# A change to a kernel

A Trainium2 kernel in raw Bass. Each change is traced through the code before it is run; then its result is given, and at the end why.

## The inputs

The reference program's inputs, by name, type and shape:

~~~text
L0_attn_a_x: float32 [16, 256, 128]
L0_attn_a_w_in: float32 [384, 128]
L0_attn_a_b_in: float32 [384]
L0_attn_a_w_out: float32 [128, 128]
L0_attn_a_b_out: float32 [128]
L0_attn_b_W_x: float32 [128, 96]
L0_attn_b_W_dt: float32 [64, 128]
L0_attn_b_b_dt: float32 [128]
L0_attn_b_A_log: float32 [128, 16]
L0_attn_b_D: float32 [128]
L0_attn_b_W_out: float32 [128, 128]
L0_attn_b_b_out: float32 [128]
L0_ffn_gate_w: float32 [128, 8]
L0_ffn_w1: float32 [8, 128, 512]
L0_ffn_w2: float32 [8, 512, 128]
~~~

## The kernel

This version passes the check below. Parts that the changes do not touch are left out, as marked.

~~~python
from contextlib import ExitStack
import concourse.bass as bass
from concourse import mybir
P = 128
F32 = mybir.dt.float32
F32R = mybir.dt.float32r
U32 = mybir.dt.uint32
I32 = mybir.dt.int32
ALU = mybir.AluOpType
ACT = mybir.ActivationFunctionType
AX = mybir.AxisListType
LN_EPS = 1e-5
SCAN_EPS = 1e-12
class Progress:
    def __init__(self, sem, events):
        self.sem, self.events, self.told = sem, events, 0
    def at(self, event, b):
        return self.sem, b * len(self.events) + (self.events.index(event) + 1)
    def done(self, event):
        assert self.events[self.told % len(self.events)] == event, (event, self.events[self.told % len(self.events)])
        self.told += 1
        return self.sem, 1
class Runs:
    def __init__(self, sem, events):
        self.sem, self.events, self.told = sem, events, 0
        self.flat = [(r, e) for r, names in enumerate(events) for e in names]
    def at(self, event, r):
        return self.sem, self.flat.index((r, event)) + 1
    def done(self, event, r):
        assert self.flat[self.told] == (r, event), (self.flat[self.told], r, event)
        self.told += 1
        return self.sem, 1
class Parts:
    def __init__(self, *parts):
        self.parts = parts
    def of(self, event):
        return next(p for p in self.parts if event in p.events)
    def at(self, event, b):
        return self.of(event).at(event, b)
    def done(self, event):
        return self.of(event).done(event)
def moe_hybrid_kernel(nc, x, wqkT, wvT, b_qk, b_v, woT, b_o, W_x, W_dt, b_dt, A_logT, D_skip, W_out, b_out2,
                      gate_w, w1, w2, out):
    NSEQ, L, D = x.shape
    T = L // P
    H = 16
    DH = D // H
    E, _, FF = w1.shape
    FC = FF // P
    R = W_dt.shape[0]
    N = A_logT.shape[0] // D
    SCALE = float(DH) ** -0.5
    assert D == P and T == 2 and FC == 4 and E == 8 and N == 16
# ... lines 54 to 60 stand in the diff
    def slots_of(ly, g):
        return GROUPS[ly][g] * T * K
    def blocks_of(ly, g):
        return (slots_of(ly, g) * P - E) // P + E
    def late(b):
        return b >= LATE
    def last_of_group(ly, b):
        g, q = group_of[ly][b]
        return q == GROUPS[ly][g] - 1
    RUNS = [(1, 0), (1, 1), (1, 2), (1, 3), (2, 0), (2, 1), (2, 2), (2, 3), (2, 4)]
    NBS = [blocks_of(*run) for run in RUNS]
    FIRST = [sum(NBS[:r]) for r in range(len(RUNS))]
    NSLOTS = [slots_of(*run) for run in RUNS]
# ... lines 74 to 79 stand in the diff
    CONSTS = 6 + 2 * E + NB + 1 + 2 * len(SEGS) + 3
    HG = 4
    LOW_COPY = (2, 1)
    CHUNKS = T * N * D // 512
    x_v = x.rearrange("b (c p) d -> b p c d", p=P)
    out_v = out.rearrange("b (c p) d -> b p c d", p=P)
    ctx = ExitStack()
    with ctx:
        def sb(name, shape, dt=F32):
            return ctx.enter_context(nc.sbuf_tensor(name, shape, dt))
        def bank(name):
            return ctx.enter_context(nc.psum_tensor(name, [P, 512], F32))
        def sem(name):
            return ctx.enter_context(nc.semaphore(name))
        ident = sb("ident", [P, P])
        upto = sb("upto", [P, P])
        seg = {n: sb(f"seg{n}", [P, E, n]) for n in SEGS}
        thr = sb("thr", [P, E])
        iotab = sb("iotab", [P, NB])
        after = sb("after", [P, P])
        ones = sb("ones", [P, P])
        iota8 = sb("iota8", [P, E])
        tick = sb("tick", [P, 3])
        copy_rows = sb("copy_rows", [P, 4])
        ln_eps = sb("ln_eps", [P, 1])
        scan_eps = sb("scan_eps", [P, 1])
        wqk_s = sb("wqk_s", [P, HG, 2, P])
# ... lines 107 to 120 left out
        X = sb("X", [P, NSEQ, T, P])
# ... lines 122 to 155 left out
        p_lv = sb("p_lv", [P, T])
        p_rs = sb("p_rs", [P, T])
        xnT = {1: sb("p_xnT", [P, L]), 2: sb("q_xnT", [P, L])}
        q_st = sb("q_st", [P, T, 6])
        q_mv = sb("q_mv", [P, T, 2])
        q_lv = sb("q_lv", [P, T])
        q_rs = sb("q_rs", [P, T])
        xnb, top, topi, eb, gbuf, pos, tw = ({} for _ in range(7))
        for ly in (1, 2):
            xnb[ly] = sb(f"xnb{ly}", [P, 2, GT[ly], P])
            top[ly] = sb(f"top{ly}", [P, GT[ly], 8])
            topi[ly] = sb(f"topi{ly}", [P, GT[ly], 8], U32)
            eb[ly] = sb(f"eb{ly}", [P, len(GROUPS[ly]), NB], I32)
            gbuf[ly] = sb(f"gbuf{ly}", [P, 2, T, K, P])
            pos[ly] = sb(f"pos{ly}", [P, len(GROUPS[ly]), GT[ly] * K], U32)
            tw[ly] = sb(f"tw{ly}", [P, len(GROUPS[ly]), GT[ly], K])
        tdiff = sb("tdiff", [P, GTM, K])
        texp = sb("texp", [P, GTM, K])
        tsum = sb("tsum", [P, GTM])
        trec = sb("trec", [P, GTM])
        hot_b = sb("hot", [P, E * GTM * K])
        inc_b = sb("inc", [P, E * GTM * K])
        rk_b = sb("rk", [P, E * GTM * K])
        gt = sb("gt", [P, E, E])
        nb = sb("nb", [P, E])
        iend = sb("iend", [P, E])
        ist = sb("ist", [P, E])
# ... lines 183 to 197 stand in the diff
        ma = bank("mix_bank")
        mp = bank("prep_bank")
        w_attn, w_scan, w_gate = (sem(f"w_{n}") for n in ("attn", "scan", "gate"))
        w_cat = sem("w_cat")
        w_ring = [sem(f"w_ring{n}") for n in range(WR)]
        c_pool, c_dve, c_act = sem("const_pool"), sem("const_dve"), sem("const_act")
# ... lines 204 to 210 stand in the diff
        rounds = range(ROUNDS)
        GROUP_HALVES = range(1, 1 + HG)
        V_HALF = 5
        GATHER_HALVES = range(10, 14)
        ROUND_HALF = 3
        def round_of(half, later=0):
            return half - ROUND_HALF - later
        def round_bank(b, r):
            return r % 4 if b < SCAN_FIRST else r % 2
        attn_dve = Parts(Progress(sem("attn_ln_dve"), ["st0", "stats0", "stats1", "xn0", "xn"]),
                         Progress(sem("attn_qk_dve"), [f"qk{g}" for g in range(HG)] + ["v"]),
                         Progress(sem("attn_max_dve"), [f"max{r}" for r in rounds]),
                         Progress(sem("attn_sum_dve"), ["rz", "attsum", "o"]),
                         Progress(sem("attn_out_dve"), ["x1"]))
        attn_act = Parts(Progress(sem("attn_ln_act"), ["ln", "rstd"]),
                         Progress(sem("attn_qk_act"), ["xnT"] + [f"qk{g}" for g in range(HG)]),
                         Progress(sem("attn_exp_act"), [f"exp{r}" for r in rounds]),
                         Progress(sem("attn_out_act"), ["oT"]))
        attn_pe = Parts(Progress(sem("attn_qk_pe"), ["xnT"] + [f"qk{g}" for g in range(HG)] + ["v"]),
                        Progress(sem("attn_score_pe"), [f"score{r}" for r in rounds]),
                        Progress(sem("attn_out_pe"), ["oT", "out"]))
        attn_pool = Progress(sem("attn_pool"), ["xb"])
        chunks = range(CHUNKS)
        scan_dve = Parts(Progress(sem("scan_dve"), ["st0", "stats0", "stats1", "u0", "u", "dpre", "dneg", "delta", "du"]),
                         Progress(sem("scan_in_dve"), [f"P{k}" for k in chunks]),
                         Progress(sem("scan_out_dve"), [f"X{k}" for k in chunks]),
                         Progress(sem("scan_add_dve"), ["x3"]))
# ... lines 238 to 242 left out
                        Progress(sem("scan_sum_pe"), [f"S{k}" for k in chunks]),
                        Progress(sem("scan_out_pe"), ["yT", "out"]))
        late_pe = Progress(sem("late_pe"), [f"Y{k}" for k in chunks] + ["out"])
        late_act = Progress(sem("late_act"), ["yT"])
        scan_pool = Parts(Progress(sem("scan_pool"), ["uD", "xb"]),
                          Progress(sem("scan_arg_pool"), [f"arg{k}" for k in chunks]),
                          Progress(sem("scan_add_pool"), ["add1", "add2", "add3", "half0", "y0", "add5", "add6", "add7", "half1", "y1", "yD"]))
        ROUTE = ["diff", "hot", "sum", "rec", "w", "inc", "gt", "nb", "iend", "ist", "a1", "a2", "a3", "a4", "posf", "pos", "le", "cnt", "eb"]
        prep_dve, prep_act, prep_pe, route_dve, route_act, route_pe, comb_dve = ({} for _ in range(7))
        for ly in (1, 2):
            prep_dve[ly] = Parts(Progress(sem(f"prep{ly}_dve"), ["st0", "stats0", "stats1", "xn0", "xn"]),
                                 Progress(sem(f"prep{ly}_top_dve"), ["top0", "top1", "topi"]))
            prep_act[ly] = Parts(Progress(sem(f"prep{ly}_act"), ["ln", "rstd"]), Progress(sem(f"prep{ly}_xnT_act"), ["xnT"]))
            prep_pe[ly] = Progress(sem(f"prep{ly}_pe"), ["xnT", "lg"])
            route_dve[ly] = Progress(sem(f"route{ly}_dve"), ROUTE)
            route_act[ly] = Progress(sem(f"route{ly}_act"), ["texp"])
            route_pe[ly] = Progress(sem(f"route{ly}_pe"), ["cnt"])
            comb_dve[ly] = Progress(sem(f"comb{ly}_dve"), ["k0", "x"])
        def pair(r, j):
            return range(max(2 * j, 0), min(2 * j + 2, NBS[r]))
        PAIRS = [-(-n // 2) for n in NBS]
        run_pe = Runs(sem("run_pe"), [[e for j in range(PAIRS[r] + 1) for e in [f"dn{b}" for b in pair(r, j - 1)]
                                       + [f"T{b}" for b in pair(r, j)] + [f"up{b}" for b in pair(r, j)]] for r in range(len(RUNS))])
        run_act = Runs(sem("run_act"), [[f"h{b}" for b in range(n)] for n in NBS])
        run_dve = Runs(sem("run_dve"), [[e for j in range(PAIRS[r] + 1) for e in [f"o{b}" for b in pair(r, j - 1)]
                                         + [f"xT{b}" for b in pair(r, j)]] for r in range(len(RUNS))])
        def block_at(n):
            r = max(r for r in range(len(RUNS)) if FIRST[r] <= n)
# ... lines 271 to 293 stand in the diff
        def routed(n):
            return [(ly, group_of[ly][b][0]) for ly, b in [(1, tail_a.get(n))] + [(2, b) for b, _ in prepared(n)]
                    if b is not None and last_of_group(ly, b)]
        def last_prepared(n):
            return (prepared(n) or [(None, 0)])[-1][0]
        def run_events(n, half):
            events = []
            for r, run in enumerate(RUNS):
                p, h, halves = RUN_FIRST[run]
                k = (n - p) * HALVES + half - h
                steps = 2 * PAIRS[r] + 1
                events += [(r, s // 2, s % 2) for s in range(steps) if s * (halves - 1) // (steps - 1) == k]
            return events
        def turns(n, half):
            return [(r, j) for r, j, up in run_events(n, half) if not up]
        def ups(n, half):
            return [(r, j) for r, j, up in run_events(n, half) if up]
        assert all(len(run_events(n, half)) <= 1 for n in range(PHASES) for half in range(HALVES))
        def scatter_of(n):
            return routed(n - 1)
        def has(b):
            return not isinstance(b, int) or 0 <= b < NSEQ
        def wait_latest(eng, *uses):
            for progress, event, b in uses:
                if has(b):
                    eng.wait_ge(*progress.at(event, b))
                    return
        def run(phase):
            for n in range(PHASES):
                phase(n)
        bank_users = [[(b, r) for b in range(NSEQ) for r in rounds if round_bank(b, r) == n] for n in range(4)]
        def user_before(b, r):
            users = bank_users[round_bank(b, r)]
            i = users.index((b, r))
            return users[i - 1] if i else None
        def qk_bank(g):
            return (ma, mp)[g % 2]
        def by_expert(t, ly, g):
            return t[:, 0:E * slots_of(ly, g)].rearrange("p (e j) -> p e j", e=E)
        def exp_slot(k):
            return rings[:, k % SLOTS]
        def rec_slot(k):
            return rings[:, SLOTS + k]
        def quarter(k):
            return k // 4, slice((k % 4) * 512, (k % 4 + 1) * 512), range((k % 4) * 4, (k % 4) * 4 + 4)
        block = ctx.enter_context(nc.Block())
        @block.sync
        def _(sp):
            def load_block_weights(r, b):
                ly = RUNS[r][0]
                n = FIRST[r] + b
                if n >= WR:
                    before, at = block_at(n - WR)
                    sp.wait_ge(*run_pe.at(f"dn{at}", before))
                e = sp.value_load(eb[ly][0:1, RUNS[r][1], b:b + 1], min_val=0, max_val=E - 1)
                sp.dma_start(wring[:, n % WR].rearrange("p a f -> p (a f)"),
                             wcat[bass.ds(e, 1)].rearrange("o p f -> p (o f)")).then_inc(w_ring[n % WR], 16)
# ... lines 351 to 360 stand in the diff
                n = min(4, NBS[r] - 4 * j)
                sp.dma_start(yg[ly, g].rearrange("(b p) d -> p b d", p=P)[:, 4 * j:4 * j + n],
                             eos[:, j % 2, 0:n * P].rearrange("p (b d) -> p b d", d=P)).then_inc(s_yg[j % 2], 16)
            sp.dma_start(X[:, 0], x_v[0]).then_inc(s_xin[0], 16)
            for dst, src in ((wqk_s, wqkT), (wv_s, wvT), (bqk_s, b_qk), (wo_s, woT)):
                sp.dma_start(dst[:], src).then_inc(w_attn, 16)
            for dst, src in ((bv_s, b_v), (bo_s, b_o)):
                sp.dma_start(dst[:], src.partition_broadcast(P)).then_inc(w_attn, 16)
            sp.dma_start(gate_s[:], gate_w).then_inc(w_gate, 16)
            for b in range(1, NSEQ):
                sp.dma_start(X[:, b], x_v[b]).then_inc(s_xin[b], 16)
            for e in range(E):
                sp.dma_start(wcat[e][:, 0:FF], w1[e]).then_inc(w_cat, 16)
# ... lines 374 to 394 stand in the diff
        @block.gpsimd
        def _(pool):
            for dst, src in ((wx_s, W_x), (wdt_s, W_dt), (wout_s, W_out)):
                pool.dma_start(dst[:], src).then_inc(w_scan, 16)
            for dst, src in ((bdt_s, b_dt), (Abc, A_logT), (D_s, D_skip), (bout_s, b_out2)):
                pool.dma_start(dst[:], src.partition_broadcast(P)).then_inc(w_scan, 16)
            pool.memset(ident[:], 0.0).then_inc(c_pool, 1)
            pool.memset(upto[:], 1.0).then_inc(c_pool, 1)
            pool.memset(after[:], 1.0).then_inc(c_pool, 1)
            pool.memset(ones[:], 1.0).then_inc(c_pool, 1)
            for e in range(E):
                pool.memset(iota8[:, e:e + 1], float(e)).then_inc(c_pool, 1)
                pool.memset(thr[:, e:e + 1], float(P * e)).then_inc(c_pool, 1)
            for b in range(NB):
                pool.memset(iotab[:, b:b + 1], float(b)).then_inc(c_pool, 1)
            for n in SEGS:
                pool.memset(seg[n][:, :, 0:1], 0.0).then_inc(c_pool, 1)
                pool.memset(seg[n][:, :, 1:], 1.0).then_inc(c_pool, 1)
            pool.memset(stage[:], 0.0).then_inc(c_pool, 1)
            pool.memset(ln_eps[:], LN_EPS).then_inc(c_pool, 1)
            pool.memset(scan_eps[:], SCAN_EPS).then_inc(c_pool, 1)
            pool.wait_ge(c_pool, CONSTS - 3)
            pool.affine_select(out=ident[:], in_=ident[:], compare_op=ALU.not_equal, fill=1.0, base=0,
                               pattern=[[-1, P]], channel_multiplier=1).then_inc(c_pool, 1)
            pool.affine_select(out=upto[:], in_=upto[:], compare_op=ALU.is_ge, fill=0.0, base=0,
                               pattern=[[1, P]], channel_multiplier=-1).then_inc(c_pool, 1)
            pool.affine_select(out=after[:], in_=after[:], compare_op=ALU.is_gt, fill=0.0, base=0,
# ... lines 422 to 448 left out
                    pool.tensor_tensor(ysum[:], rec_slot(k - 1), rec_slot(k), ALU.add).then_inc(*scan_pool.done(f"add{k}"))
                    return
                pool.wait_ge(*scan_pool.at(f"add{k - 1}", b))
                pool.tensor_tensor(ysum[:], ysum[:], rec_slot(k), ALU.add).then_inc(*scan_pool.done(f"add{k}"))
                if k % 4 == 3:
                    pool.wait_ge(*scan_pool.at(f"add{k}", b))
                    pool.tensor_tensor(ysum[:, 0:2 * D], ysum[:, 0:2 * D], ysum[:, 2 * D:4 * D],
                                       ALU.add).then_inc(*scan_pool.done(f"half{c}"))
                    pool.wait_ge(*scan_pool.at(f"half{c}", b))
                    wait_latest(pool, (scan_pe, "yT", b - 2))
                    pool.tensor_tensor(y_b[:, b % 2, c], ysum[:, 0:D], ysum[:, D:2 * D], ALU.add).then_inc(*scan_pool.done(f"y{c}"))
            def scan_rest(b):
                pool.wait_ge(*scan_dve.at("u", b))
                if late(b - 2):
                    pool.wait_ge(*late_pe.at("Y7", b - 2 - LATE))
                else:
                    wait_latest(pool, (scan_pool, "yD", b - 2))
                pool.tensor_tensor(uD_b[:, b % 2], u_s[:], D_s[:].unsqueeze(1).broadcast_to([P, T, P]),
                                   ALU.mult).then_inc(*scan_pool.done("uD"))
                pool.tensor_tensor(X[:, b], X[:, b], bout_s[:].unsqueeze(1).broadcast_to([P, T, P]),
                                   ALU.add).then_inc(*scan_pool.done("xb"))
            def scan_skip(b):
                pool.wait_ge(*scan_pool.at("y1", b))
                y = y_b[:, b % 2]
                pool.tensor_tensor(y, y, uD_b[:, b % 2], ALU.add).then_inc(*scan_pool.done("yD"))
            def scatter_rows(ly, g, n):
# ... lines 475 to 486 stand in the diff
                r = RUNS.index((ly, g))
                if m == 0:
                    for n in range(2):
                        pool.wait_ge(s_yg[n], all_stored(r, n))
                    wait_latest(pool, (comb_dve[ly], "x", b - 2))
                c, k = m // K, m % K
                n = (q * T + c) * K + k
                pool.indirect_dma_start(gbuf[ly][:, b % 2, c, k], None, yg[ly, g],
                                        bass.IndirectOffsetOnAxis(ap=pos[ly][:, g, n:n + 1], axis=0)).then_inc(s_g[ly, b % 2], 16)
            def phase(n):
                a, c, cm, ct, cn = (m.get(p) for m, p in ((head, n), (front, n), (middle, n), (tail_s, n), (front, n + 1)))
                if n == 0:
                    pool.wait_ge(c_act, 1)
                    pool.tensor_scalar(Abc[:], Abc[:], -1.0, None, ALU.mult).then_inc(c_pool, 1)
                    pool.wait_ge(c_pool, CONSTS + 1)
                for half in range(HALVES):
                    if half == 0 and a is not None:
                        attn_residual(a)
                    if half % 2 == 0 and half >= 2 and cm is not None:
                        pool.wait_ge(*scan_dve.at(f"P{half // 2 - 1}", cm))
                    if half % 2 == 0 and half // 2 + 1 < CHUNKS and cm is not None:
                        scan_exponents(cm, half // 2 + 1)
                    if half == 14 and c is not None:
                        scan_exponents(c, 0)
                    if half == 0 and ct is not None:
                        pool.wait_ge(*scan_dve.at(f"P{CHUNKS - 1}", ct))
                    if half == 0 and ct is not None and not late(ct):
# ... lines 514 to 523 left out
                    for ly, g in scatter_of(n):
                        total = slots_of(ly, g)
                        spread = HALVES if cm is not None else 1
# ... lines 527 to 530 left out
                    for m in range(T * K):
                        for b in final_at(n, half, m):
                            gather_rows(2, b, m)
            run(phase)
        @block.scalar
        def _(act):
# ... lines 537 to 546 left out
            def attn_qk(b, g):
# ... lines 548 to 551 left out
                for n in range(2):
                    last = act.activation(qk[:, g, n, :], qk_bank(g)[:, n * L:(n + 1) * L], ACT.Identity, bias=bqk_m[:, g, n:n + 1],
                                          scale=copy_rows[:, LOW_COPY[n]:LOW_COPY[n] + 1])
                last.then_inc(*attn_act.done(f"qk{g}"))
            def attn_exp(b, r):
                act.wait_ge(*attn_dve.at(f"max{r}", b))
                s = sc[round_bank(b, r)]
                for c in range(T):
                    last = act.activation(s[:, c * L:(c + 1) * L], s[:, c * L:(c + 1) * L], ACT.Exp, bias=nmx_b[:, b % 2, c, r:r + 1],
                                          accum_out=Z_b[:, b % 2, c, r:r + 1])
                last.then_inc(*attn_act.done(f"exp{r}"))
# ... lines 563 to 606 left out
            def route_exp(ly, g):
                act.wait_ge(*route_dve[ly].at("diff", g))
                n = GROUPS[ly][g] * T
                act.activation(texp[:, 0:n], tdiff[:, 0:n], ACT.Exp).then_inc(*route_act[ly].done("texp"))
            def hidden(r, b):
                act.wait_ge(*run_pe.at(f"up{b}", r))
                act.activation(hid[:, b % 2], hb[b % 2][:], ACT.Relu).then_inc(*run_act.done(f"h{b}", r))
# ... lines 614 to 620 left out
            def phase(n):
                a, at, c, cm, ct = (m.get(n) for m in (head, tail_a, front, middle, tail_s))
                for half in range(HALVES):
# ... lines 624 to 637 left out
                    for b, later in prepared(n):
                        if half == 8 + later:
# ... lines 640 to 671 left out
                    if at is not None and round_of(half, 1) + HALVES in rounds:
                        attn_exp(at, round_of(half, 1) + HALVES)
# ... lines 674 to 679 left out
            run(phase)
        @block.vector
        def _(dve):
            dve.wait_ge(c_pool, CONSTS)
            dve.tensor_reduce(copy_rows[:], ident[:].rearrange("p (j r d) -> p r j d", j=HG, d=DH), AX.XY,
# ... lines 685 to 710 left out
            def attn_qk(b, g):
                dve.wait_ge(*attn_act.at(f"qk{g}", b))
                for n in range(2):
                    last = dve.scalar_tensor_tensor(out=qk[:, g, n, :], in0=qk_bank(g)[:, n * L:(n + 1) * L],
                                                    scalar=bqk_s[:, g, n:n + 1], in1=qk[:, g, n, :].bitcast(F32), op0=ALU.add,
                                                    op1=ALU.subtract)
                last.then_inc(*attn_dve.done(f"qk{g}"))
# ... lines 718 to 759 left out
            def scan_inputs(b, k):
                c, _, states = quarter(k)
                bc, du = bc_b[:, b % 2], du_b[:, b % 2]
                dve.wait_ge(*scan_act.at(f"L{k}", b))
                if k == 0:
                    dve.wait_ge(*scan_dve.at("du", b))
                    wait_latest(dve, (scan_pe, f"S{CHUNKS - 1}", b - 1))
                for n in states:
                    e = exp_slot(k)[:, (n % 4) * D:(n % 4 + 1) * D]
                    last = dve.scalar_tensor_tensor(out=Pw[:, c, n * D:(n + 1) * D], in0=e, scalar=bc[:, c, n:n + 1], in1=du[:, c, :], op0=ALU.mult, op1=ALU.mult)
                last.then_inc(*scan_dve.done(f"P{k}"))
            def scan_weigh(b, k):
                c, _, states = quarter(k)
                bc = bc_b[:, b % 2]
                dve.wait_ge(*scan_pe.at(f"S{k}", b))
                dve.wait_ge(*scan_act.at(f"r{k}", b))
                for n in states:
                    s = slice((n % 4) * D, (n % 4 + 1) * D)
                    last = dve.scalar_tensor_tensor(out=rec_slot(k)[:, s], in0=sc[2 + k % 2][:, s], scalar=bc[:, c, N + n:N + n + 1],
                                                    in1=rec_slot(k)[:, s], op0=ALU.mult, op1=ALU.mult)
                last.then_inc(*scan_dve.done(f"X{k}"))
            def scan_add(b):
                dve.wait_ge(*(late_pe.at("out", b - LATE) if late(b) else scan_pe.at("out", b)))
                dve.wait_ge(*scan_pool.at("xb", b))
                o = late_bank[b % 2][:, L:L + T * P] if late(b) else ma[:, 0:T * P]
                dve.tensor_tensor(X[:, b], o.rearrange("p (c d) -> p c d", c=T), X[:, b],
                                  ALU.add).then_inc(*scan_dve.done("x3"))
            def prep_stats(ly, b):
                dve.wait_ge(*(attn_dve.at("x1", b) if ly == 1 else scan_dve.at("x3", b)))
                stats(prep_dve[ly], b, *((p_st, p_mv) if ly == 1 else (q_st, q_mv)))
            def prep_norm(ly, b):
                g, q = group_of[ly][b]
                if q == 0 and g >= 2:
                    dve.wait_ge(s_scat, rows_scattered(RUNS.index((ly, g - 2))))
                normalise(prep_dve[ly], prep_act[ly], b, *((p_mv, p_rs) if ly == 1 else (q_mv, q_rs)), xnb[ly][:, g % 2, q * T:(q + 1) * T], ("xn0", "xn"))
            def prep_top(ly, b):
                pr, q = prep_dve[ly], group_of[ly][b][1]
                dve.wait_ge(*prep_pe[ly].at("lg", b))
                dve.memset(tick[:, 1:2], 0.0)
                for c in range(T):
                    dve.max(top[ly][:, q * T + c, :], mp[:, L + c * E:L + (c + 1) * E]).then_inc(*pr.done(f"top{c}"))
                dve.wait_ge(*pr.at("top1", b))
                dve.memset(tick[:, 2:3], 0.0)
                for c in range(T):
                    last = dve.max_index(topi[ly][:, q * T + c, :], top[ly][:, q * T + c, :], mp[:, L + c * E:L + (c + 1) * E])
                last.then_inc(*pr.done("topi"))
            def route_hot(ly, g):
                ro = route_dve[ly]
                dve.wait_ge(*prep_dve[ly].at("topi", sum(GROUPS[ly][:g + 1]) - 1))
                n = GROUPS[ly][g] * T
                dve.tensor_tensor(tdiff[:, 0:n], top[ly][:, 0:n, 0:K], top[ly][:, 0:n, 0:1].broadcast_to([P, n, K]),
                                  ALU.subtract).then_inc(*ro.done("diff"))
                dve.tensor_tensor(by_expert(hot_b, ly, g).rearrange("p e (c k) -> p e c k", k=K),
                                  topi[ly][:, 0:n, 0:K].unsqueeze(1).broadcast_to([P, E, n, K]),
                                  iota8[:].unsqueeze(2).unsqueeze(3).broadcast_to([P, E, n, K]), ALU.is_equal).then_inc(*ro.done("hot"))
            def route_weights(ly, g):
                ro = route_dve[ly]
                dve.wait_ge(*route_act[ly].at("texp", g))
                n = GROUPS[ly][g] * T
                dve.tensor_reduce(tsum[:, 0:n], texp[:, 0:n], AX.X, ALU.add).then_inc(*ro.done("sum"))
                dve.wait_ge(*ro.at("sum", g))
                dve.reciprocal(trec[:, 0:n], tsum[:, 0:n]).then_inc(*ro.done("rec"))
                dve.wait_ge(*ro.at("rec", g))
                dve.tensor_tensor(tw[ly][:, g, 0:n], texp[:, 0:n], trec[:, 0:n].unsqueeze(2).broadcast_to([P, n, K]),
# ... lines 824 to 848 left out
            def route_rows(ly, g):
# ... lines 850 to 857 left out
                dve.tensor_scalar(pos[ly][:, g, 0:w], posf[:, 0:w], -1.0, None, ALU.add).then_inc(*ro.done("pos"))
                dve.tensor_tensor(le[:], iend[:].unsqueeze(1).broadcast_to([P, NB, E]), iotab[:].unsqueeze(2).broadcast_to([P, NB, E]),
# ... lines 860 to 864 left out
            def combine(ly, b):
                cd, (g, q) = comb_dve[ly], group_of[ly][b]
                dve.wait_ge(s_g[ly, b % 2], 16 * T * K * (b // 2 + 1))
                dve.wait_ge(*(attn_dve.at("x1", b) if ly == 1 else scan_dve.at("x3", b)))
                for k in range(K):
                    if k:
                        dve.wait_ge(*cd.at("k0", b))
                    for c in range(T):
                        last = dve.scalar_tensor_tensor(out=X[:, b, c], in0=gbuf[ly][:, b % 2, c, k], scalar=tw[ly][:, g, q * T + c, k:k + 1],
                                                        in1=X[:, b, c], op0=ALU.mult, op1=ALU.add)
                    last.then_inc(*cd.done("k0" if k == 0 else "x"))
            def block_xT(r, b):
                dve.wait_ge(*run_pe.at(f"T{b}", r))
                dve.tensor_copy(xT[:, b % 2], hb[b % 2][:, 0:P]).then_inc(*run_dve.done(f"xT{b}", r))
            def block_out(r, b):
                j = b // 4
                dve.wait_ge(*run_pe.at(f"dn{b}", r))
# ... lines 882 to 884 left out
                dve.tensor_copy(eos[:, j % 2, o:o + P], hb[b % 2][:, 0:P]).then_inc(*run_dve.done(f"o{b}", r))
# ... lines 886 to 893 left out
            def phase(n):
                a, at, c, cm, ct = (m.get(n) for m in (head, tail_a, front, middle, tail_s))
                for half in range(HALVES):
# ... lines 897 to 924 left out
                    for b, later in prepared(n):
                        if half == (12 if later else 9):
# ... lines 927 to 955 left out
                    if at is not None and round_of(half) + HALVES in rounds:
                        attn_max(at, round_of(half) + HALVES)
# ... lines 958 to 960 left out
            run(phase)
        @block.tensor
        def _(pe):
# ... lines 964 to 968 left out
            def transposes(dst, src, progress, event):
                for c in range(T):
                    last = pe.transpose(dst[:, c * P:(c + 1) * P], src[:, c, :], ident[:])
                last.then_inc(*progress.done(event))
# ... lines 973 to 990 left out
            def token_products(dst, srcT, w, progress, event):
                for c in range(T):
                    last = pe.matmul(dst[:, c * P:(c + 1) * P], srcT[:, c * P:(c + 1) * P], w[:], start=True, stop=True)
                last.then_inc(*progress.done(event))
# ... lines 995 to 998 left out
            def attn_qk(n, b, g):
# ... lines 1000 to 1005 left out
                for w in range(2):
                    last = pe.matmul(qk_bank(g)[:, w * L:(w + 1) * L], wqk_s[:, g, w, :], a_xnT[:], start=True, stop=True)
                last.then_inc(*attn_pe.done(f"qk{g}"))
# ... lines 1009 to 1011 left out
            def attn_score(n, b, r):
# ... lines 1013 to 1015 left out
                if user_before(b, r):
                    before, last = user_before(b, r)
                    pe.wait_ge(*attn_act.at(f"exp{last}", before))
                rows = slice(32 * j, 32 * j + 3 * DH)
                for c in range(T):
                    last = pe.matmul(sc[round_bank(b, r)][:, c * L:(c + 1) * L], qk[rows, g, 0, c * P:(c + 1) * P], qk[rows, g, 1, :],
                                     start=True, stop=True)
                last.then_inc(*attn_pe.done(f"score{r}"))
# ... lines 1024 to 1040 left out
            def scan_xdbl(b):
                pe.wait_ge(*scan_act.at("uT", b))
                pe.matmul(ma[0:R, 0:L], wx_s[:, 0:R], uT[:], start=True, stop=True)
                for c in range(T):
                    o = L + c * 2 * N
                    last = pe.matmul(ma[:, o:o + 2 * N], uT[:, c * P:(c + 1) * P], wx_s[:, R:R + 2 * N], start=True, stop=True)
                last.then_inc(*scan_pe.done("xdbl"))
# ... lines 1048 to 1055 left out
            def scan_sums(b, k):
# ... lines 1057 to 1062 left out
                else:
                    before, last = bank_users[2 + k][-1]
                    pe.wait_ge(*attn_act.at(f"exp{last}", before))
# ... lines 1066 to 1068 left out
                for m, (w, v) in enumerate(products):
                    last = pe.matmul(sc[2 + k % 2][:], w[:], v, start=(m == 0), stop=(m == len(products) - 1))
                last.then_inc(*scan_pe.done(f"S{k}"))
            def late_sum(b, k):
# ... lines 1073 to 1079 left out
                if k % 4 == 0:
                    pe.wait_ge(*scan_pool.at("uD", b))
                    pe.matmul(y, uD_b[:, b % 2, c], ident[:], start=True, stop=False)
                pe.wait_ge(*scan_dve.at(f"X{k}", b))
                for n in range(4):
                    last = pe.matmul(y, rec_slot(k)[:, n * D:(n + 1) * D], ident[:], start=False, stop=(k % 4 == 3 and n == 3))
                last.then_inc(*late_pe.done(f"Y{k}"))
# ... lines 1087 to 1099 left out
                pe.wait_ge(*scan_act.at("yT", b))
                token_products(ma, yTs, wout_s, scan_pe, "out")
            def prep_xnT(n, ly, b):
                if ly == 1:
                    if prepared(n):
                        pe.wait_ge(*prep_dve[2].at("topi", prepared(n)[0][0]))
                elif len(prepared(n)) == 2 and b == prepared(n)[1][0]:
                    pe.wait_ge(*prep_dve[2].at("topi", b - 1))
                elif n in tail_a:
                    pe.wait_ge(*attn_dve.at("x1", tail_a[n]))
                else:
                    mp_free(n)
                pe.wait_ge(*prep_dve[ly].at("xn", b))
                g, q = group_of[ly][b]
                transposes(mp, xnb[ly][:, g % 2, q * T:(q + 1) * T], prep_pe[ly], "xnT")
            def prep_logits(ly, b):
                pe.wait_ge(*prep_act[ly].at("xnT", b))
                for c in range(T):
                    last = pe.matmul(mp[:, L + c * E:L + (c + 1) * E], xnT[ly][:, c * P:(c + 1) * P], gate_s[:], start=True, stop=True)
                last.then_inc(*prep_pe[ly].done("lg"))
            def route_counts(n, ly, g):
                if ly == 2 and n in tail_a:
                    pe.wait_ge(*prep_dve[1].at("topi", tail_a[n]))
                pe.wait_ge(*route_dve[ly].at("hot", g))
                w = E * slots_of(ly, g)
                h = hot_b[:, 0:w]
                pe.matmul(mp[:, 0:w], upto[:], h, start=True, stop=True)
# ... lines 1127 to 1139 stand in the diff
                pe.wait_ge(w_ring[n % WR], 16 * (n // WR + 1))
                for k in range(FC):
                    f = slice(k * P, (k + 1) * P)
                    last = pe.matmul(hb[b % 2][:, f], wring[:, n % WR, 0, f], xT[:, b % 2], start=True, stop=True)
                last.then_inc(*run_pe.done(f"up{b}", r))
            def block_down(r, b):
                n = FIRST[r] + b
                pe.wait_ge(*run_act.at(f"h{b}", r))
                for k in range(FC):
                    f = slice(k * P, (k + 1) * P)
                    last = pe.matmul(hb[b % 2][:, 0:P], hid[:, b % 2, f], wring[:, n % WR, 1, f], start=(k == 0), stop=(k == FC - 1))
                last.then_inc(*run_pe.done(f"dn{b}", r))
            def run_downs(n, half):
                for r, j in turns(n, half):
                    for b in pair(r, j - 1):
                        block_down(r, b)
            def run_half(n, half):
                for r, j in turns(n, half):
                    for b in pair(r, j):
                        block_T(r, b)
                for r, j in ups(n, half):
                    for b in pair(r, j):
                        block_up(r, b)
            def phase(n):
                a, at, c, cm, ct = (m.get(n) for m in (head, tail_a, front, middle, tail_s))
                for half in range(HALVES):
                    if half == 0 and a is not None:
# ... lines 1167 to 1183 left out
                    for b, later in prepared(n):
                        if half == 8 + later:
                            prep_xnT(n, 2, b)
                        if half == 9 + later:
# ... lines 1188 to 1212 left out
                    if at is not None and round_of(half) + HALVES in rounds:
                        attn_score(n, at, round_of(half) + HALVES)
                    run_half(n, half)
            run(phase)
_DRAM = ["x", "wqkT", "wvT", "b_qk", "b_v", "woT", "b_o", "W_x", "W_dt", "b_dt", "A_logT", "D", "W_out", "b_out",
         "gate_w", "w1", "w2"]
def kernel(**inputs):
# ... lines 1220 to 1224 left out
    D = a["L0_attn_a_x"].shape[-1]
# ... lines 1226 to 1248 left out
    for name in _DRAM:
        v = _np.ascontiguousarray(host[name])
        arrays[f"in_{name}"] = v
        args.append(nc.dram_tensor(f"in_{name}", v.shape, _mybir.dt.from_np(v.dtype), kind="ExternalInput").ap())
    shape = a["L0_attn_a_x"].shape
    args.append(nc.dram_tensor("out_0", shape, F32, kind="ExternalOutput").ap())
# ... lines 1255 to 1257 left out
~~~

## The check

Each version is built for the chip and then run in the instruction-level simulator with its race detector on. The run must end, and the outputs must be finite and agree with the reference within bounds. A version can fail by a data race, a semaphore race, a deadlock, NaN or inf, wrong values, a read of memory that it has not written, or a refusal by the build. The simulator fills memory that was never written with NaN and refuses most reads of bytes that still belong to an earlier tile. The race detector takes semaphore waits and drains, with what follows from them, as order. Queue order serves between TensorE's matmuls and transposes, except in the row-tile case below; on another engine it does not order a compute instruction's write after an earlier compute instruction's read, whatever the distance. It also counts as data races, when nothing orders them, two engines on one PSUM bank and 32-partition quadrant, reads included; two matmuls from different row tiles of one tiling mode into one bank and quadrant; and two Pool instructions in which different Q7 cores both read or both write the same 16 partitions, the cores being counted from each operand's start partition. A wait on an engine's compute instruction covers its earlier compute instructions. Most reads of SBUF or PSUM bytes last written under another tensor's name are refused, padding included.

## Change 1, to the kernel above

~~~diff
--- before.py
+++ after.py
@@ -54,7 +54,7 @@
     HALVES = 16
     ROUNDS = H
     K = 2
-    GROUPS = {1: (4, 4, 4, 4), 2: (6, 4, 2, 2, 2)}
+    GROUPS = {1: (4, 4, 4, 4), 2: (6, 4, 3, 2, 1)}
     group_of = {ly: [(g, q) for g, n in enumerate(sizes) for q in range(n)] for ly, sizes in GROUPS.items()}
     GT = {ly: T * max(sizes) for ly, sizes in GROUPS.items()}
     GTM = max(GT.values())
@@ -74,6 +74,10 @@
     NB = max(NBS)
     STORES = [-(-n // 4) for n in NBS]
     SEGS = sorted(set(NSLOTS))
+    RING = 6
+    ZEROS = 2 * -(-NB // (4 * RING))
+    CHUNK = [sum(STORES[:r]) for r in range(len(RUNS))]
+    EARLY = [RUNS.index(run) for run in ((2, 1), (2, 3), (2, 4))]
     WR = 4
     SCAN_FIRST = 9
     LATE = 7
@@ -183,15 +187,15 @@
         posf = sb("posf", [P, GTM * K])
         le = sb("le", [P, NB, E])
         cnt = sb("cnt", [P, NB])
-        stage = sb("stage", [P, NB, P])
+        stage = sb("stage", [P, 4 * RING, P])
         wring = sb("wring", [P, WR, 2, FF])
         xT = sb("xT", [P, 2, P])
         hid = sb("hid", [P, 2, FF])
         eos = sb("eos", [P, 2, 4 * P])
         wcat = nc.dram_tensor("wcat", [E, P, 2 * FF], F32).ap()
-        xg = nc.dram_tensor("xg", [NB * P, P], F32).ap()
+        xg = [nc.dram_tensor(f"xg{n}", [NB * P, P], F32).ap() for n in range(2)]
         yg = {(ly, n): nc.dram_tensor(f"yg{ly}{n}", [blocks_of(ly, n) * P, P], F32).ap() for ly, n in RUNS}
-        xg_v = xg.rearrange("(b p) d -> p b d", p=P)
+        xg_v = [x.rearrange("(b p) d -> p b d", p=P) for x in xg]
         hb = [bank("h_bank0"), bank("h_bank1")]
         sc = [bank(f"sc_bank{n}") for n in range(4)]
         late_bank = [sc[0][:, 0:512], sc[1][:, 0:512]]
@@ -204,7 +208,7 @@
         s_xin = [sem(f"xin_loaded{n}") for n in range(NSEQ)]
         s_zero = sem("xg_zeroed")
         s_scat = sem("rows_scattered")
-        s_xg = [sem(f"stage_loaded{n}") for n in range(max(STORES))]
+        s_xg = [sem(f"stage_loaded{n}") for n in range(RING)]
         s_yg = [sem(f"rows_stored{n}") for n in range(2)]
         s_g = {(ly, n): sem(f"gathered{ly}{n}") for ly in (1, 2) for n in range(2)}
         s_out = sem("out_stored")
@@ -271,23 +275,27 @@
             return r, n - FIRST[r]
         def rows_scattered(r):
             return 16 * sum(NSLOTS[:r + 1])
-        def stage_loads(r, j):
-            return 16 * sum(1 for s in STORES[:r + 1] if j < s)
+        def stage_loaded(r, j):
+            m = CHUNK[r] + j
+            return s_xg[m % RING], 16 * (m // RING + 1)
+        def stage_slot(r, b):
+            return 4 * ((CHUNK[r] + b // 4) % RING) + b % 4
         def stores_done(r, j):
             return 16 * (sum(len(range(j % 2, s, 2)) for s in STORES[:r]) + j // 2 + 1)
         def all_stored(r, parity):
             return 16 * sum(len(range(parity, s, 2)) for s in STORES[:r + 1])
         RUN_FIRST = {(1, 0): (6, 0, 34), (1, 1): (10, 0, 38), (1, 2): (14, 0, 38), (1, 3): (18, 0, 34), (2, 0): (20, 4, 42),
-                     (2, 1): (23, 0, 26), (2, 2): (25, 0, 17), (2, 3): (26, 3, 17), (2, 4): (27, 4, 17)}
+                     (2, 1): (23, 0, 26), (2, 2): (25, 0, 22), (2, 3): (26, 7, 17), (2, 4): (27, 9, 13)}
         head, tail_a, front, middle, tail_s = ({} for _ in range(5))
         for b in range(NSEQ):
             head[b], tail_a[b + 1] = b, b
             n = SCAN_FIRST + b
             front[n], middle[n + 1], tail_s[n + 2] = b, b, b
-        FINAL_FIRST = [(23, 4), (24, 4), (25, 0), (25, 8), (26, 4), (26, 10), (27, 6), (28, 5)]
+        FINAL = [(23, 4, (0, 1)), (24, 4, (2, 3)), (25, 0, (4, 5)), (25, 5, (6, 7)), (25, 10, (8, 9)), (27, 1, (10, 11)), (27, 8, (12,)),
+                 (27, 12, (13, 14)), (28, 6, (15,))]
         PHASES = 29
         def final_at(n, half, later=0):
-            return [b for i, (p, h) in enumerate(FINAL_FIRST) for b in (2 * i, 2 * i + 1) if (n - p) * HALVES + half - h == later]
+            return [b for p, h, bs in FINAL for b in bs if (n - p) * HALVES + half - h == later]
         def prepared(n):
             early = tail_s.get(n - 1)
             return [(b, 0) for b in [early] if b is not None and not late(b)] + [(b, 2) for b in [tail_s.get(n)] if b is not None and late(b)]
@@ -351,10 +359,12 @@
             def load_stage(r, j):
                 if j == 0:
                     sp.wait_ge(s_scat, rows_scattered(r))
-                    if r:
-                        sp.wait_ge(*run_pe.at(f"T{NBS[r - 1] - 1}", r - 1))
-                n = slice(4 * j, min(4 * j + 4, NBS[r]))
-                sp.dma_start(stage[:, n], xg_v[:, n]).then_inc(s_xg[j], 16)
+                m = CHUNK[r] + j
+                if m >= RING:
+                    before = max(q for q in range(len(RUNS)) if CHUNK[q] <= m - RING)
+                    sp.wait_ge(*run_pe.at(f"T{min(4 * (m - RING - CHUNK[before]) + 3, NBS[before] - 1)}", before))
+                n, o = min(4, NBS[r] - 4 * j), 4 * (m % RING)
+                sp.dma_start(stage[:, o:o + n], xg_v[r % 2][:, 4 * j:4 * j + n]).then_inc(stage_loaded(r, j)[0], 16)
             def store_rows(r, j):
                 ly, g = RUNS[r]
                 sp.wait_ge(*run_dve.at(f"o{min(4 * j + 3, NBS[r] - 1)}", r))
@@ -374,21 +384,39 @@
                 sp.dma_start(wcat[e][:, FF:2 * FF].rearrange("f (k d) -> f k d", k=FC),
                              w2[e].rearrange("(k f) d -> f k d", f=P)).then_inc(w_cat, 16)
             sp.wait_ge(c_pool, CONSTS)
-            sp.dma_start(xg_v, stage[:]).then_inc(s_zero, 16)
+            for o in range(0, NB, 4 * RING):
+                n = min(4 * RING, NB - o)
+                for v in xg_v:
+                    sp.dma_start(v[:, o:o + n], stage[:, 0:n]).then_inc(s_zero, 16)
             sp.wait_ge(w_cat, 16 * 2 * E)
-            sp.wait_ge(s_zero, 16)
-            for r, (ly, g) in enumerate(RUNS):
+            sp.wait_ge(s_zero, 16 * ZEROS)
+            def begin(r):
+                ly, g = RUNS[r]
                 sp.wait_ge(*route_dve[ly].at("eb", g))
-                for b in range(WR):
+                load_stage(r, 0)
+                load_stage(r, 1)
+                for b in range(2):
                     load_block_weights(r, b)
-                for j in range(STORES[r]):
-                    load_stage(r, j)
+            for r in range(len(RUNS)):
+                if r not in EARLY:
+                    begin(r)
+                    for b in range(2, WR):
+                        load_block_weights(r, b)
+                load_stage(r, 2)
                 for b in range(WR, NBS[r]):
+                    if b % 4 == 0 and 3 <= b // 4 + 1 < STORES[r]:
+                        load_stage(r, b // 4 + 1)
                     load_block_weights(r, b)
                     if b % 4 == 3 and b >= 7:
                         store_rows(r, (b - 7) // 4)
-                for j in range((NBS[r] - 8) // 4 + 1, STORES[r]):
+                last = STORES[r] - 1
+                for j in range((NBS[r] - 8) // 4 + 1, last):
                     store_rows(r, j)
+                if r + 1 in EARLY:
+                    begin(r + 1)
+                    for b in range(2, WR):
+                        load_block_weights(r + 1, b)
+                store_rows(r, last)
             sp.wait_ge(s_out, 16 * NSEQ)
         W_ATTN = 16 * 6
         W_SCAN = 16 * 7
@@ -475,12 +503,12 @@
                 r = RUNS.index((ly, g))
                 if n == 0:
                     pool.wait_ge(*route_dve[ly].at("pos", g))
-                    if r:
-                        for j in range(STORES[r - 1]):
-                            pool.wait_ge(s_xg[j], stage_loads(r - 1, j))
+                    if r >= 2:
+                        for j in range(max(STORES[r - 2] - RING, 0), STORES[r - 2]):
+                            pool.wait_ge(*stage_loaded(r - 2, j))
                     else:
-                        pool.wait_ge(s_zero, 16)
-                pool.indirect_dma_start(xg, bass.IndirectOffsetOnAxis(ap=pos[ly][:, g, n:n + 1], axis=0),
+                        pool.wait_ge(s_zero, 16 * ZEROS)
+                pool.indirect_dma_start(xg[r % 2], bass.IndirectOffsetOnAxis(ap=pos[ly][:, g, n:n + 1], axis=0),
                                         xnb[ly][:, g % 2, n // K], None).then_inc(s_scat, 16)
             def gather_rows(ly, b, m):
                 g, q = group_of[ly][b]
@@ -1127,13 +1155,13 @@
                 pe.matmul(mp[:, w:2 * w], ones[:], h, start=True, stop=True).then_inc(*route_pe[ly].done("cnt"))
             def block_T(r, b):
                 if b % 4 == 0:
-                    pe.wait_ge(s_xg[b // 4], stage_loads(r, b // 4))
+                    pe.wait_ge(*stage_loaded(r, b // 4))
                 if b >= 2:
                     pe.wait_ge(*run_dve.at(f"o{b - 2}", r))
                 elif r:
                     last = NBS[r - 1]
                     pe.wait_ge(*run_dve.at(f"o{last - 2 + (b + last) % 2}", r - 1))
-                pe.transpose(hb[b % 2][:, 0:P], stage[:, b], ident[:]).then_inc(*run_pe.done(f"T{b}", r))
+                pe.transpose(hb[b % 2][:, 0:P], stage[:, stage_slot(r, b)], ident[:]).then_inc(*run_pe.done(f"T{b}", r))
             def block_up(r, b):
                 n = FIRST[r] + b
                 pe.wait_ge(*run_dve.at(f"xT{b}", r))
~~~

### Trace

1. Hunks in order.
- `GROUPS[2]` becomes (6, 4, 3, 2, 1); `slots_of`, `blocks_of` and `SEGS` follow.
- `RING`, `ZEROS`, `CHUNK`, `EARLY` are new.
- `stage` shrinks to 24 blocks; `xg` becomes two DRAM tensors.
- `s_xg` becomes one semaphore per ring slot (6).
- `stage_loaded` and `stage_slot` replace `stage_loads`; `RUN_FIRST` and `FINAL` are retimed.
- `load_stage` waits for the T of chunk m−6 and reads `xg_v[r % 2]`.
- SP zeroes both `xg`, and calls `begin(r+1)` before the last store for the runs in `EARLY`.
- `scatter_rows` waits for the loads of run r−2 where it waited for those of r−1; `s_scat` stays a single semaphore.
- `block_T` uses the ring.

2. Sizes. Blocks are slots+7. `NBS` = 23,23,23,23,31,23,19,15,11; `STORES` = 6,6,6,6,8,6,5,4,3; `CHUNK` = 0,6,12,18,24,32,38,43,47. `SEGS` has 5 members, so CONSTS = 6+16+31+1+10+3 = 67. The Pool memsets number 4+16+31+10+3 = 64 = CONSTS−3, as waited for. `stage` gives back 3584 bytes per partition and the new `seg` tensors take 384+128. Space is no concern.

3. Zeroing. NB=31 gives o=0 (24 blocks) and o=24 (7), on two tensors: 4 DMAs, and `ZEROS` = 2·ceil(31/24) = 4. Every row of both tensors is written before any load. `load_stage` runs after the wait on 16·4, so overwriting `stage` is ordered after the zeroing reads.

4. Ring. Run 0 loads chunks 0..5 without a T wait; run 1 j=0 is m=6, before=0, and waits `T3` of run 0. Run 4 j=7 is m=31, m−6=25, before=4, T7. Run 8 j=2 is m=49, m−6=43, before=7, T3. A partial chunk is clamped by `NBS[before] - 1`. Each slot's next load follows its last transpose, and PE waited for that slot's value before it, so slot semaphores cannot be met by a later load. `stage_slot` uses the same m. All j are covered: 0,1,2 explicitly, then b=8 gives 3 and so on.

5. Could `begin` ahead of the last store deadlock? begin(5) needs the scatter of phase 21 and dn27..dn30 of run 4 (halves 324 to 365); gathers of run 4 start at (23,4). begin(7) needs `eb` from phase 25 and scatters of phase 26; the first gathers of run 6 are at (27,1). begin(8) needs scatters of phase 27 half 0, and run 7's gathers stand at (27,12). Run 7 `block_out` on eos parity 0 needs store (6,4), issued after begin(7), whose waits lie in run 6's own work. No printed cycle appears.

6. Schedule indices. Runs 4..8 occupy halves 324–365, 368–393, 400–421, 423–439, 441–453 of 464. They are disjoint, and steps (33,25,21,17,13) fit within the spans. The assertion of one event per half holds.

7. xg reuse. Run r writes `xg[r%2]` after `stage_loaded(r-2, j)` for the last six chunks. For r−2=4 these are j=2..7, all six slots; chunks 24 and 25 share the slots of 30 and 31 and lie below those counts. Those loads followed the scatters of r−2, so write-after-read and write-after-write are both closed.

8. Now `s_scat`. SP does `sp.wait_ge(s_scat, rows_scattered(r))`, a cumulative count. All scatters add 16 to it. Formerly scatter r waited for every load of r−1, hence for all scatters of r−1. That wait is removed. Question: can increments of run r come before the scatters of run r−1 have landed? Indirect DMAs from one queue need not complete in order, as the Trainium skill says in "DMA: Bandwidth & Descriptors", and it warns that two in-flight DMAs sharing a semaphore can satisfy a count for each other.

9. Other orders, run by run. Layer-1 scatters stand in phases 5, 9, 13, 17. With `cn` and `GATHER_HALVES`, the gathers of runs 0, 1, 2 would start in phases 8, 12, 16; the calling lines are left out. They wait for `all_stored` on Pool itself, which would close runs 1..3.
Run 5: last block 9, routed in phase 20. Run 4's `T0` at (20,4) waits for `stage_loaded(4, 0)`, behind `s_scat`; the late preparation's PE work for block 9 starts at half 10 of that phase. PE order and then `pos` therefore place run 5's scatters after run 4's. Run 6 is routed in phase 23 behind T0 at (23,0); run 7 in 25 behind (25,0); run 8 in 26 behind (26,7). Those close.

10. Run 4 differs. Group (2,0) ends with b=5; `tail_s[16]` = 5, so `prepared(17)` holds (5,0), `routed(17)` holds (2,0), and its scatters begin in phase 18. Run 3 (b=15, `tail_a[16]`) scatters in phase 17. There `cm` = 7, so `spread` = 16, one of its 16 scatters per half if spread evenly (the spreading lines are left out). Phase 18 spreads 24.
Run 3's first transpose stands at (18,0), at the end of PE's half 0, and the gathers of run 3 are not due until phase 20. Run 4 waits for `pos` of (2,0), prepared in phase 17, and for the loads of run 2. Neither covers run 3's scatters.

11. Could something else on Pool close it? Phase 18 half 0 has `scan_dve.at("P7", 7)`, scan exponents and possibly adds; these depend on the scan, with no printed wait for run 3's rows. `prep_norm` waits on `s_scat` only for g ≥ 2, and (2,0) has g=0. The gathers due in phase 17 belong to b=9, run 2. So the last scatter of run 3 and the first of run 4 can be in flight together.

12. Consequence. `rows_scattered(3)` = 16·64 = 1024. Sixty-three completed scatters plus the first of run 4 reach 1024 while one row group of run 3 is missing. SP's wait can then be met by different increments, and the load from `xg[1]` would be unordered with that scatter. The scatter targets differ (`xg[1]`, `xg[0]`), so the semaphore is the first object to go wrong.

13. Remaining places. The smaller group (2,4) shrinks its `tw`, `pos` and `hot_b` slices. The `GT[2]` maximum stays 12, so `xnb`, `top` and `topi` are unchanged. `FINAL` covers blocks 0..15 once each.

14. Forecast: ring, zeroing and early begin hold on the printed lines. The dropped order between scatters of runs 3 and 4 leaves the shared `s_scat` count ambiguous, which a happens-before detector meets as a semaphore race; the possible data race on `xg[1]` follows from it. The doubt lies in the unseen spreading and routing lines.

Verdict before the run: it fails with a semaphore race (chance of passing: 25 in 100).

### Result

The version failed with a semaphore race.

~~~text
SemaphoreRace: Pool (I-4111) increments semaphore 128:rows_scattered from 1024 to 1040 and is not ordered after SP (I-1203)'s wait for it >= 1024, which can be met by Pool (I-3999) (incremented it to 784), Pool (I-4002) (incremented it to 800), Pool (I-4011) (incremented it to 816), Pool (I-4014) (incremented it to 832), Pool (I-4030) (incremented it to 848), Pool (I-4033) (incremented it to 864), Pool (I-4043) (incremented it to 880), Pool (I-4046) (incremented it to 896), Pool (I-4052) (incremented it to 912), Pool (I-4055) (incremented it to 928), Pool (I-4061) (incremented it to 944), Pool (I-4070) (incremented it to 960), Pool (I-4079) (incremented it to 976), Pool (I-4085) (incremented it to 992), Pool (I-4095) (incremented it to 1008), Pool (I-4098) (incremented it to 1024) and also by Pool (I-4002) (incremented it to 800), Pool (I-4011) (incremented it to 816), Pool (I-4014) (inc
~~~

## Trying a fix

Steps 8, 10 and 12 found it. I-1203 is run 3's `load_stage` wait for `rows_scattered(3)` = 1024; I-3999 to I-4098 are its sixteen scatters, I-4111 run 4's first. Pool must see `rows_scattered(r - 1)` before run r's scatters; one wait covers every run, and `prep_norm`'s counts too.

~~~diff
--- before.py
+++ after.py
@@ -504,4 +504,6 @@
                 if n == 0:
                     pool.wait_ge(*route_dve[ly].at("pos", g))
+                    if r:
+                        pool.wait_ge(s_scat, rows_scattered(r - 1))
                     if r >= 2:
                         for j in range(max(STORES[r - 2] - RING, 0), STORES[r - 2]):
~~~

Every increment of run r now follows all increments that a wait for an earlier run counts, so no count can be met by a substitute. The new wait needs only scatters that Pool has already issued, so it adds no cycle, and the two `xg` tensors stay independent of the loads of run r-1. No memory or semaphore is added. The remaining risk is a second fault in the ring or the early `begin`, stopped short of by the first report. Chance of passing: 84 in 100.

The patched version passed the check.

The run confirms that Pool's wait for `rows_scattered(r - 1)` closes the race and that the build and the run end with it; it was not run on a chip. This cures the fault: run r cannot add to `s_scat` before the earlier counts are complete. At the boundary of runs 3 and 4 it gives up the overlap between the last scatters of one run and the first of the next. The same line serves `prep_norm`'s wait, which no run tested alone.

## Why change 1 failed

The rule: an increment that a wait does not count, but that could stand in for a counted one, must be ordered after that wait or after the increments that it counts. Before the change `pool.wait_ge(s_xg[j], stage_loads(r - 1, j))` gave this, since those loads follow SP's wait.

A chip could be harmed: the Trainium skill's DMA page says that DMAs in flight on one semaphore can fill each other's count, with stale reads observed, so run 3's load of `xg[1]` could miss rows.

The trace in hindsight. The forecast was right. Steps 8, 10 and 12 decided it, and they hold.

Step 5 is too narrow where it puts the waits of begin(7) in run 6's own work: they also include run 7's `eb` and scatters and run 5's `T22`. These too come before run 7's `block_out`, and the patched version, with the same early `begin`, ended.

Step 7 is too strong for run 3 where it says that the loads of run r−2 followed its scatters: in the failed version SP's wait before run 3's loads could be met without all of that run's scatters, as step 12 says.

Step 9's closing of runs 1 to 3 rests on left-out gather calls, step 10's even spread on left-out spreading lines, and step 5's eos wait on left-out lines of `block_out`. The result settles the doubt kept in step 14 for the boundary of runs 3 and 4: no unseen line orders run 4's first scatter there. The possible data race on `xg[1]` was not reported; the patched version removes its cause, since run 4 adds to the semaphore only after all of run 3's scatters have landed.

To carry over. When a buffer is doubled and its reuse wait moves from run r−1 to r−2, check whether that wait also kept the next run's DMAs off a shared cumulative semaphore; look for any boundary between runs where no other order replaces it.
